# A change to a kernel

A Trainium2 kernel in Tile for eight cores. Each change is traced through the code before it is run; then its result is given, and at the end why.

## The inputs

From the reference program:

~~~python
kernel_name = 'mk_prb_d1_jaxref_r4_65530d'
_drawn_inputs = setup_float32
def setup_float32(seed: int=0):
    np.random.seed(seed)
    _w = jnp.asarray
    def _L0_attn_setup():
        import jax, jax.numpy as jnp
        import numpy as np
        B, S, D_MODEL, N_HEADS = (2, 512, 512, 16)
        HEAD_DIM = D_MODEL // N_HEADS
        ROPE_BASE = 10000.0
        def _rope_cos_sin(seq_len, head_dim, dtype):
            inv_freq = 1.0 / ROPE_BASE ** (jnp.arange(0, head_dim, 2, dtype=jnp.float32) / head_dim)
            t = jnp.arange(seq_len, dtype=jnp.float32)
            freqs = jnp.outer(t, inv_freq)
            emb = jnp.concatenate([freqs, freqs], axis=-1)
            return (jnp.cos(emb).astype(dtype), jnp.sin(emb).astype(dtype))
        def _rotate_half(x):
            half = x.shape[-1] // 2
            return jnp.concatenate([-x[..., half:], x[..., :half]], axis=-1)
        def _apply_rope(q, k):
            cos, sin = _rope_cos_sin(q.shape[2], q.shape[3], q.dtype)
            cos = cos[None, None]
            sin = sin[None, None]
            q = q * cos + _rotate_half(q) * sin
            k = k * cos + _rotate_half(k) * sin
            return (q, k)
        key = jax.random.key(0)
        kx, kq, kk, kv, ko = jax.random.split(key, 5)
        s = 1.0 / np.sqrt(D_MODEL)
        return {'x': jax.random.normal(kx, (B, S, D_MODEL), dtype=jnp.float32), 'Wq': jax.random.normal(kq, (D_MODEL, D_MODEL), dtype=jnp.float32) * s, 'Wk': jax.random.normal(kk, (D_MODEL, D_MODEL), dtype=jnp.float32) * s, 'Wv': jax.random.normal(kv, (D_MODEL, D_MODEL), dtype=jnp.float32) * s, 'Wo': jax.random.normal(ko, (D_MODEL, D_MODEL), dtype=jnp.float32) * s}
    _L0_attn_in = _L0_attn_setup()
    def _L0_ffn_setup():
        import jax, jax.numpy as jnp
        import numpy as np
        NUM_EXPERTS_PER_TOK = 2
        key = jax.random.key(0)
        k1, k2, k3, k4 = jax.random.split(key, 4)
        B, S, D, O, E = (4, 512, 512, 512, 8)
        x = jax.random.normal(k1, (B, S, D), dtype=jnp.float32)
        gate_w = jax.random.normal(k2, (E, D), dtype=jnp.float32) * (1.0 / np.sqrt(D))
        expert_w = jax.random.normal(k3, (E, O, D), dtype=jnp.float32) * (1.0 / np.sqrt(D))
        expert_b = jax.random.normal(k4, (E, O), dtype=jnp.float32) * 0.01
        return {'x': x, 'gate_w': gate_w, 'expert_w': expert_w, 'expert_b': expert_b}
    _L0_ffn_in = _L0_ffn_setup()
    _d = {'L0_attn_x': _L0_attn_in['x'], 'L0_attn_Wq': _L0_attn_in['Wq'], 'L0_attn_Wk': _L0_attn_in['Wk'], 'L0_attn_Wv': _L0_attn_in['Wv'], 'L0_attn_Wo': _L0_attn_in['Wo'], 'L0_ffn_gate_w': _L0_ffn_in['gate_w'], 'L0_ffn_expert_w': _L0_ffn_in['expert_w'], 'L0_ffn_expert_b': _L0_ffn_in['expert_b']}
    _x0 = _d['L0_attn_x']
    _d['L0_attn_x'] = jax.random.normal(jax.random.fold_in(jax.random.key(0), 1), (8, 512, 512), dtype=_x0.dtype)
    del _x0
    return _d
def setup_float32(seed=0):
    import zlib
    import numpy as np
    out = dict(_drawn_inputs(seed))
    spreads = {}
    factors = {'L0_ffn_expert_b': 8.0}
    for name, (base, spread) in spreads.items():
        noise = np.random.default_rng([zlib.crc32(name.encode()), seed]).standard_normal(out[name].shape)
        drawn = base * np.exp(spread * noise) if base else spread * noise
        out[name] = jnp.asarray(drawn.astype(out[name].dtype))
    for name, factor in factors.items():
        out[name] = (out[name] * factor).astype(out[name].dtype)
    return out
def setup_inputs():
    return {k: jnp.asarray(v).astype(jnp.bfloat16) for k, v in setup_float32(0).items()}
~~~

## The kernel

This version passes the check below.

~~~python
import numpy as np
from concourse import bass, mybir
from concourse.libnrt import (
    PhysicalAddress,
    get_dma_mask_from_physical,
    logical_to_physical_core_id,
)
DT = mybir.dt
BF = DT.bfloat16
FH = DT.float16
F32 = DT.float32
I32 = DT.int32
U16 = DT.uint16
AF = mybir.ActivationFunctionType
ALU = mybir.AluOpType
ET = mybir.EngineType
AX = mybir.AxisListType
S, D, H, HD, E = 512, 512, 16, 32, 8
C = 64
NT = S // 128
def input_shard_spec():
    return {"L0_attn_x": (("core_a", "core_b", "hbm"), None, None)}
def _rope_tables():
    import ml_dtypes
    inv = 1.0 / 10000.0 ** (np.arange(0, HD, 2, dtype=np.float32) / HD)
    fr = np.outer(np.arange(S, dtype=np.float32), inv)
    emb = np.concatenate([fr, fr], axis=-1).T
    sign = np.where(np.arange(HD) < HD // 2, -1.0, 1.0)[:, None]
    t = np.concatenate([np.tile(np.cos(emb), (4, 1)), np.tile(sign * np.sin(emb), (4, 1))], axis=1)
    return t.astype(ml_dtypes.bfloat16)
def _mats():
    import ml_dtypes
    before = np.triu(np.ones((128, 128), np.float32), 1)
    ones = np.ones((128, 128), np.float32)
    return np.concatenate([before, ones], axis=1).astype(ml_dtypes.bfloat16)
def _consts():
    import ml_dtypes
    io8 = np.tile(np.arange(E, dtype=np.float32), (128, 1))
    io64 = np.tile(np.arange(1, C + 1, dtype=np.float32), (128, 1))
    t = np.concatenate([_rope_tables().astype(np.float32), io8, io64], axis=1)
    return t.astype(ml_dtypes.bfloat16)
def _off():
    t = np.arange(E)[None, :] * 2 * C + np.arange(NT)[:, None] // 2 * C - 1
    return np.tile(t.reshape(1, NT * E), (128, 1)).astype(np.float32)
def _sel():
    import ml_dtypes
    return np.repeat(np.eye(E, dtype=np.float32), 128, axis=1).astype(ml_dtypes.bfloat16)
def kernel(tc, ins, outs):
    nc = tc.nc
    x_d = ins["L0_attn_x"]
    out = outs[0]
    v, sc, g, pe = nc.vector, nc.scalar, nc.gpsimd, nc.tensor
    d_mats = nc.inline_tensor(_mats())
    d_cst = nc.inline_tensor(_consts())
    d_sel = nc.inline_tensor(_sel())
    d_off = nc.inline_tensor(_off())
    keys_np = np.concatenate([np.tile(np.arange(S), (128, 1)), np.arange(128)[:, None] + 128 * np.arange(NT)[None, :]], axis=1)
    d_keys = nc.inline_tensor(keys_np.astype(np.float32))
    scale = 1.0 / float(np.sqrt(np.float32(HD)))
    with (
        tc.sbuf_pool(name="sb", bufs=1) as sb,
        tc.sbuf_pool(name="dn", bufs=1) as dn,
        tc.sbuf_pool(name="wk", bufs=2) as wk,
        tc.sbuf_pool(name="pTp", bufs=5) as pTp,
        tc.sbuf_pool(name="sw", bufs=1) as sw,
        tc.sbuf_pool(name="rq", bufs=8) as rq,
        tc.sbuf_pool(name="rp", bufs=8) as rp,
        tc.psum_pool(name="pss", bufs=2) as pss,
        tc.psum_pool(name="psv", bufs=1) as psv,
        tc.psum_pool(name="pso", bufs=3) as pso,
    ):
        every = sb.tile([128, E, NT, D], BF, name="every")
        x = sb.tile([128, NT, D], BF, name="x")
        xr = x_d[0].rearrange("(t p) d -> p t d", p=128)
        mats = sb.tile([128, 256], BF, name="mats")
        cst = sb.tile([128, 2 * S + E + C], BF, name="cst")
        sel = sb.tile([8, E, 128], BF, name="sel")
        gw = sb.tile([8, D], BF, name="gw")
        eb = sb.tile([40, D], BF, name="eb")
        wT = {}
        xT = dn.tile([128, 4, S], BF, name="xT", tag="0")
        def load(k, src):
            tag = {"Wq": "1", "Wk": "2", "Wv": "3"}.get(k)
            wT[k] = (dn if tag else sb).tile([128, 4, 512], BF, name="w" + str(k), tag=tag or "w" + str(k))
            nc.sync.dma_start_transpose(out=wT[k][:], in_=src)
        sc.preload_act_table_set("natural_log_exp_and_others")
        nc.sync.dma_start(out=x[:, 0:1], in_=xr[:, 0:1])
        nc.scalar.dma_start(out=x[:, 1:2], in_=xr[:, 1:2])
        nc.sync.dma_start(out=x[:, 2:3], in_=xr[:, 2:3])
        nc.scalar.dma_start(out=x[:, 3:4], in_=xr[:, 3:4])
        nc.scalar.dma_start(out=mats[:], in_=d_mats[:, :])
        load("Wq", ins["L0_attn_Wq"][:, :])
        load("Wk", ins["L0_attn_Wk"][:, :])
        nc.sync.dma_start(out=cst[:], in_=d_cst[:, :])
        nc.sync.dma_start(out=gw[:], in_=ins["L0_ffn_gate_w"][:, :])
        nc.sync.dma_start_transpose(out=xT[:], in_=x_d[0])
        load("Wv", ins["L0_attn_Wv"][:, :])
        off = sb.tile([128, NT, E], F32, name="off")
        nc.sync.dma_start(out=off[:].rearrange("p h e -> p (h e)"), in_=d_off[:, :])
        rows_d = tc.dram_tile([E * 2 * C, D], BF, name="rows_d")
        zero = sb.tile([128, 512], BF, name="zero")
        v.memset(zero[:].bitcast(F32), 0.0)
        nc.sync.dma_start(
            out=rows_d[:, :].rearrange("(p r) d -> p r d", r=8), in_=zero[:, None, :].to_broadcast([128, 8, D])
        )
        for h in range(2):
            nc.sync.dma_start(out=eb[32 * h : 32 * h + 8, :], in_=ins["L0_ffn_expert_b"][:, :])
        nc.sync.dma_start(out=sel[:].rearrange("p e m -> p (e m)"), in_=d_sel[:, :])
        for e in range(E):
            load(e, ins["L0_ffn_expert_w"][e])
        cos, sin = cst[:, 0:512], cst[:, 512:1024]
        io8 = cst[:, 2 * S : 2 * S + E]
        io64 = cst[:, 2 * S + E :]
        before, ones = (mats[:, 128 * k : 128 * k + 128] for k in range(2))
        warm = zero
        pw = pso.tile([128, S], F32, name="pw", tag="o")
        for k in range(8):
            pe.matmul(pw[:], lhsT=warm[:, 0:128], rhs=warm[:], start=True, stop=True)
        ident = sb.tile([128, 128], BF, name="ident")
        idn = ident[:]
        g.memset(idn, 1.0)
        g.affine_select(
            out=idn, in_=idn, pattern=[[-1, 128]], compare_op=ALU.is_equal, fill=0.0, base=0, channel_multiplier=1
        )
        tri = sb.tile([128, 128], BF, name="tri")
        g.memset(tri[:], 1.0)
        g.affine_select(
            out=tri[:], in_=tri[:], pattern=[[1, 128]], compare_op=ALU.is_ge, fill=0.0, base=0, channel_multiplier=-1
        )
        eps = sb.tile([128, 1], F32, name="eps")
        v.memset(eps[:], 1e-5)
        onef = sb.tile([128, 128], F32, name="onef")
        g.memset(onef[:], 1.0)
        xnT = sb.tile([128, 4, S], BF, name="xnT")
        xn = sb.tile([128, NT, D], BF, name="xn")
        st = sb.tile([128, NT, 6], F32, name="st")
        mv = sb.tile([128, NT, 2], F32, name="mv")
        rs = sb.tile([128, NT], F32, name="rs")
        nm = sb.tile([128, NT], F32, name="nm")
        def stats(t):
            v.bn_stats(st[:, t, :], x[:, t, :])
            v.bn_aggr(mv[:, t, :], st[:, t, :])
            sc.activation(rs[:, t : t + 1], mv[:, t, 1:2], AF.Ln, bias=eps[:])
            sc.activation(rs[:, t : t + 1], rs[:, t : t + 1], AF.Exp, scale=-0.5)
        def normalise(t):
            v.tensor_scalar(xn[:, t, :], x[:, t, :], mv[:, t, 0:1], rs[:, t : t + 1], op0=ALU.subtract, op1=ALU.mult)
            tp = pso.tile([128, 4, 128], BF, name="tp", tag="o")
            for d in range(4):
                pe.transpose(tp[:, d, :], xn[:, t, d * 128 : d * 128 + 128], idn)
            sc.activation(xnT[:, :, t * 128 : t * 128 + 128], tp[:], AF.Copy)
        gT = sb.tile([128, 4, 8], BF, name="gT")
        shp = [128, NT, E]
        L = sb.tile([128, NT, E], F32, name="L")
        top = sb.tile([128, NT, 8], F32, name="top")
        ti = sb.tile([128, NT, 8], U16, name="ti")
        w12 = sb.tile([128, 2, NT], F32, name="w12")
        e2 = sb.tile([128, NT], F32, name="e2")
        gs = sb.tile([128, E], F32, name="gs")
        wg = sb.tile([128, NT, E], BF, name="wg")
        oh = sb.tile([128, 2, NT, E], F32, name="oh")
        wgT = sb.tile([40, 2, 128], BF, name="wgT")
        wgs = sb.tile([8, S], BF, name="wgs")
        mk = sb.tile([128, NT, E], BF, name="mk")
        slot = sb.tile([128, NT, E], BF, name="slot")
        one = {i: sb.tile([128, E, C], BF, name="one%d" % i) for i in (2, 0)}
        Xs = [sb.tile([128, 4, E, 2 * C], BF, name="Xs%d" % p) for p in range(2)]
        ys = [sb.tile([128, E, D], BF, name="ys%d" % p) for p in range(2)]
        def gate_weights():
            tg = pso.tile([128, 4, 8], BF, name="tg", tag="o")
            for d in range(4):
                pe.transpose(tg[:, d, :], gw[:, d * 128 : d * 128 + 128], idn[0:8, 0:8])
            v.tensor_copy(gT[:], tg[:])
        def gate():
            pl = pso.tile([128, NT + 1, E], F32, name="pl", tag="o")
            for d in range(4):
                pe.matmul(pl[:, NT, :], lhsT=ones, rhs=gT[:, d, :], start=d == 0, stop=d == 3)
            for t in range(NT):
                for d in range(4):
                    pe.matmul(pl[:, t, :], lhsT=xT[:, d, t * 128 : t * 128 + 128], rhs=gT[:, d, :], start=d == 0, stop=d == 3)
            v.tensor_copy(gs[:], pl[:, NT, :])
            v.tensor_tensor(L[:], gs[:, None, :].to_broadcast(shp), nm[:, :, None].to_broadcast(shp), op=ALU.mult)
            v.tensor_tensor(L[:], L[:], pl[:, 0:NT, :], op=ALU.add)
            for t in range(NT):
                v.max(top[:, t, :], L[:, t, :])
            for t in range(NT):
                v.max_index(ti[:, t, :], top[:, t, :], L[:, t, :])
            for k in range(2):
                v.tensor_tensor(oh[:, k], io8[:, None, :].to_broadcast(shp), ti[:, :, k : k + 1].to_broadcast(shp), op=ALU.is_equal)
            v.tensor_tensor(mk[:], oh[:, 0], oh[:, 1], op=ALU.add)
        def place():
            pp = pso.tile([128, NT, E], F32, name="pp", tag="o")
            pe.matmul(pp[:].rearrange("p t e -> p (t e)"), lhsT=before, rhs=mk[:].rearrange("p t e -> p (t e)"), start=True, stop=True)
            v.scalar_tensor_tensor(slot[:], pp[:], 1.0, mk[:], op0=ALU.add, op1=ALU.mult)
        sh = [128, E, C]
        def mark(i):
            v.tensor_tensor(
                one[i][:],
                io64[:, None, :].to_broadcast(sh),
                slot[:, i, :, None].to_broadcast(sh),
                op=ALU.is_equal,
            )
        def differ():
            v.tensor_tensor(e2[:], top[:, :, 1], top[:, :, 0], op=ALU.subtract)
            v.tensor_tensor(e2[:], e2[:], rs[:], op=ALU.mult)
        def weigh():
            sc.activation(e2[:], e2[:], AF.Exp)
            v.tensor_scalar(w12[:, 0], e2[:], 1.0, None, op0=ALU.add)
            v.reciprocal(w12[:, 0], w12[:, 0])
            v.tensor_tensor(w12[:, 1], e2[:], w12[:, 0], op=ALU.mult)
            for k in range(2):
                v.tensor_tensor(oh[:, k], oh[:, k], w12[:, k, :, None].to_broadcast(shp), op=ALU.mult)
            v.tensor_tensor(wg[:], oh[:, 0], oh[:, 1], op=ALU.add)
        def dispatch_two(i, dd, engines):
            p, h = i % 2, i // 2
            pd = pss.tile([128, 2, E, C], F32, name="pd2", tag="s")
            for k in range(2):
                d = 2 * dd + k
                pe.matmul(
                    pd[:, k],
                    lhsT=xn[:, i, d * 128 : d * 128 + 128],
                    rhs=one[i][:],
                    start=True,
                    stop=True,
                )
            for k in range(2):
                (sc.copy if engines[k] == "a" else v.tensor_copy)(Xs[p][:, 2 * dd + k, :, h * C : h * C + C], pd[:, k])
        ad = sb.tile([128, NT, E], F32, name="ad")
        over = sb.tile([128, NT, E], F32, name="over")
        at4 = sb.tile([128, 2, NT, E], F32, name="at4")
        rowf = sb.tile([128, 2, NT], F32, name="rowf")
        row = sb.tile([128, 2, NT], I32, name="row")
        def slot_rows():
            v.tensor_tensor(ad[:], slot[:], off[:], op=ALU.add)
            v.tensor_scalar(over[:], slot[:], float(C), 65536.0, op0=ALU.is_gt, op1=ALU.mult)
        def token_rows():
            v.tensor_tensor(ad[:], ad[:], over[:], op=ALU.add)
            v.tensor_tensor(at4[:], oh[:], ad[:, None, :, :].to_broadcast([128, 2, NT, E]), op=ALU.mult)
            v.reduce_sum(rowf[:], at4[:], axis=AX.X)
            v.tensor_copy(row[:], rowf[:])
        scatters = []
        def scatter(i, k):
            put = g.indirect_dma_start(
                rows_d[:, :],
                bass.IndirectOffsetOnAxis(ap=row[:, k, i : i + 1], axis=0),
                xn[:, i, :],
                None,
                bounds_check=E * 2 * C - 1,
                oob_is_err=False,
            )
            for other in scatters:
                tc.declare_no_dep(put.ins, other, reason="different rows")
            scatters.append(put.ins)
        def gather(k):
            got = nc.sync.dma_start_transpose(
                out=Xs[1][:, :, 4 * k : 4 * k + 4, :].rearrange("p d e c -> p d (e c)"), in_=rows_d[k * 512 : k * 512 + 512, :]
            )
            for put in scatters:
                tc.add_manual_dep(
                    got.ins,
                    put.name,
                    mybir.DependencyInfo(mybir.DependencyClass.Sync, mybir.DependencyReason.DATA),
                    reason="reads the rows",
                )
        ys_d = [tc.dram_tile([E * 2 * C, D], BF, name="ys_d%d" % p) for p in range(2)]
        yt, dg = {}, {}
        def room(p):
            both = dn.tile([128, 2, 2, D], BF, name="yt%d" % p, tag="02"[p])
            g.memset(both[:].rearrange("p i k d -> p (i k d)").bitcast(F32), 0.0)
            for h in range(2):
                yt[p + 2 * h] = both[:, h]
        def diagonals():
            for i in (2, 0, 3, 1):
                for k in range(2):
                    dg[i, k] = sb.tile([128, 128], BF, name="dg%d%d" % (i, k))
                    g.tensor_scalar(dg[i, k][:], idn, w12[:, k, i : i + 1], None, op0=ALU.mult)
        def merge(i, po, cols=slice(0, D)):
            for k in range(2):
                pe.matmul(po[:, cols], lhsT=dg[i, k][:], rhs=yt[i][:, k, cols], start=False, stop=False)
        def store(p, e0, e1):
            nc.sync.dma_start(
                out=ys_d[p][e0 * 2 * C : e1 * 2 * C, :].rearrange("(e s) d -> s e d", s=2 * C), in_=ys[p][:, e0:e1, :]
            )
        def fetch(i, k):
            g.indirect_dma_start(
                yt[i][:, k, :],
                None,
                ys_d[i % 2][:, :],
                bass.IndirectOffsetOnAxis(ap=row[:, k, i : i + 1], axis=0),
                bounds_check=E * 2 * C - 1,
                oob_is_err=False,
            )
        def expert(p, e):
            py = pso.tile([128, D], F32, name="py", tag="o")
            for d in range(4):
                pe.matmul(py[:], lhsT=Xs[p][:, d, e, :], rhs=wT[e][:, d, :], start=d == 0, stop=d == 3)
            if (e % 2 == 0 or e > 4) if p else e in (2, 3, 5, 7):
                sc.activation(ys[p][:, e, :], py[:], AF.Copy)
            else:
                v.tensor_copy(ys[p][:, e, :], py[:])
        def gate_transposed():
            tw = pso.tile([40, 2, 128], BF, name="tw", tag="o")
            for t in range(NT):
                h = t // 2
                pe.transpose(tw[32 * h : 32 * h + 8, t % 2, :], wg[:, t, :], idn, tile_position=(0, 32 * h))
            for h in range(2):
                v.tensor_copy(wgT[32 * h : 32 * h + 8], tw[32 * h : 32 * h + 8])
        def bias(p, po, cols=slice(0, D), start=False):
            for h in range(2):
                rows = slice(32 * h, 32 * h + 8)
                pe.matmul(po[h][:, cols], lhsT=wgT[rows, p, :], rhs=eb[rows, cols], start=start, stop=False, tile_position=(32 * h, 0))
        def bias_even():
            for i in (2, 0):
                pos[i] = pso.tile([128, D], F32, name="po", tag="o")
            bias(0, [pos[0], pos[2]], start=True)
        def safe_gates():
            tw = pso.tile([8, S], BF, name="tws", tag="o")
            for t in range(NT):
                pe.transpose(tw[:, t * 128 : t * 128 + 128], wg[:, t, :], idn)
            v.tensor_copy(wgs[:], tw[:])
        qk = sb.tile([128, 4, 2, S], BF, name="qk")
        t12 = {}
        pqs = {}
        def rotations(z, oo):
            for b in range(2):
                pq = pqs[z, oo]
                qs = rq.tile([128, S], BF, name="qs")
                sc.activation(qs[:], pq[b], AF.Copy)
                g.tensor_tensor(qk[:, 2 * oo + b, z], qs[:], cos, op=ALU.mult)
                t12[z, 2 * oo + b] = qs
        halves = list(range(HD // 2, HD)) + list(range(HD // 2))
        def twist(z, o, engine=v):
            t2 = rp.tile([128, S], BF, name="t2")
            v.stream_shuffle(t2[:], t12[z, o][:], halves)
            engine.tensor_tensor(t2[:], t2[:], sin, op=ALU.mult)
            t12[z, o] = t2
        def q_product():
            for oo in range(2):
                pq = pss.tile([128, 2, S], F32, name="pq", tag="s")
                pqs[0, oo] = [pq[:, 0], pq[:, 1]]
            stats(0)
            stats(1)
            normalise(0)
            for t in range(NT):
                if t + 2 < NT:
                    stats(t + 2)
                if t + 1 < NT:
                    normalise(t + 1)
                ts = slice(t * 128, t * 128 + 128)
                for o in range(4):
                    for d in range(4):
                        pe.matmul(
                            pqs[0, o // 2][o % 2][:, ts],
                            lhsT=wT["Wq"][:, d, o * 128 : o * 128 + 128],
                            rhs=xnT[:, d, ts],
                            start=d == 0,
                            stop=d == 3,
                        )
            v.tensor_scalar(nm[:], mv[:, :, 0], -1.0, None, op0=ALU.mult)
        def k_product(oo):
            if oo:
                pq = pss.tile([128, 2, S], F32, name="pq", tag="s")
                pq = [pq[:, 0], pq[:, 1]]
            else:
                pq = [pso.tile([128, S], F32, name="pq", tag="o")[:] for _ in range(2)]
            for b in range(2):
                for d in range(4):
                    c0 = (2 * oo + b) * 128
                    pe.matmul(pq[b], lhsT=wT["Wk"][:, d, c0 : c0 + 128], rhs=xnT[:, d, :], start=d == 0, stop=d == 3)
            pqs[1, oo] = pq
        def rotate(z, o):
            v.tensor_tensor(qk[:, o, z], qk[:, o, z], t12[z, o][:], op=ALU.add)
        V = sb.tile([128, NT, H, HD + 1], BF, name="V")
        g.memset(V[:, :, :, HD : HD + 1], 1.0)
        def values(t):
            pv = pso.tile([128, D], F32, name="pv", tag="o")
            for d in range(4):
                pe.matmul(pv[:], lhsT=xnT[:, d, t * 128 : t * 128 + 128], rhs=wT["Wv"][:, d, :], start=d == 0, stop=d == 3)
            sc.activation(V[:, t, :, 0:HD], pv[:].rearrange("p (h d) -> p h d", d=HD), AF.Copy)
        mine = sb.tile([128, NT, D], BF, name="mine")
        sums = sb.tile([128, NT, H], F32, name="sums")
        aTs = sb.tile([128, NT, 4, 128], BF, name="aTs")
        ds = bass.ds
        def transposed(i, atf, d0=0, d1=4, engine="dve"):
            tpa = pso.tile([128, 4, 128], BF, name="tpa", tag="o")
            for d in range(d0, d1):
                pe.transpose(tpa[:, d, :], atf[:, d * 128 : d * 128 + 128], idn)
            if engine == "both":
                sc.copy(aTs[:, i, 0:2], tpa[:, 0:2])
                v.tensor_copy(aTs[:, i, 2:4], tpa[:, 2:4])
            else:
                v.tensor_copy(aTs[:, ds(i, 1), d0:d1], tpa[:, None, d0:d1])
        ats, pTs = {}, {}
        def flat(i):
            at, w = ats[i]
            return at[:, w].rearrange("p h d -> p (h d)")
        def scores(units, engine):
            blocks = [(i, q, j) for i, q in units for j in range(i)] + [(i, q, i) for i, q in units]
            n = 128 * len(blocks)
            m = 128 * len(units)
            ps = [pss.tile([128, 2, 512], F32, name="ps", tag="s") for _ in range(2)]
            for c, (i, q, j) in enumerate(blocks):
                for r in range(4):
                    p0 = 32 * r
                    pe.matmul(
                        ps[r // 2][:, r % 2, c * 128 : c * 128 + 128],
                        lhsT=qk[p0 : p0 + 32, q, 1, j * 128 : j * 128 + 128],
                        rhs=qk[p0 : p0 + 32, q, 0, i * 128 : i * 128 + 128],
                        start=True,
                        stop=True,
                        tile_position=(p0, 0),
                    )
            for k in range(2):
                pT = pTp.tile([128, 2, 512], BF, name="pT")
                sc.activation(pT[:, :, 0:n], ps[k][:, :, 0:n], AF.Exp, scale=scale)
                last = pT[:, :, n - m : n].rearrange("p r (b t) -> p r b t", t=128)
                if engine is g:
                    g.affine_select(
                        out=last,
                        in_=last,
                        pattern=[[0, 2], [0, m // 128], [1, 128]],
                        compare_op=ALU.is_ge,
                        fill=0.0,
                        base=0,
                        channel_multiplier=-1,
                    )
                else:
                    v.tensor_tensor(last, last, tri[:, None, None, :].to_broadcast([128, 2, m // 128, 128]), op=ALU.mult)
                for c, (i, q, j) in enumerate(blocks):
                    for r in range(2):
                        pTs[i, j, 4 * q + 2 * k + r] = pT[:, r, c * 128 : c * 128 + 128]
        av = psv.tile([128, 2, 4, HD + 1], F32, name="av")
        at2 = sb.tile([128, 2, H, HD], BF, name="at2")
        def mix(units):
            m = len(units)
            i0, q0 = units[0]
            same = units[-1][0] == i0
            for w, (i, q) in enumerate(units):
                if i not in ats:
                    at = wk.tile([128, 1, H, HD], BF, name="at") if same else at2
                    ats[i] = (at, 0 if same else w)
            for w, (i, q) in enumerate(units):
                for r in range(4):
                    for j in range(i + 1):
                        pe.matmul(
                            av[:, w, r, :],
                            lhsT=pTs[i, j, 4 * q + r],
                            rhs=V[:, j, 4 * q + r, :],
                            start=j == 0,
                            stop=j == i,
                        )
            h = slice(4 * q0, 4 * q0 + 4)
            t0 = {2: 0, 3: 2, 1: 3}[i0]
            if m == 1 or not same:
                at = ats[i0][0][:, 0:m, h, :]
                sm = sums[:, t0 : t0 + m, h, None]
            else:
                at = ats[i0][0][:, 0, 4 * q0 : 4 * q0 + 8, :].rearrange("p (w h) c -> p w h c", w=2)
                sm = sums[:, t0, 4 * q0 : 4 * q0 + 8, None].rearrange("p (w h) c -> p w h c", w=2)
            rc = wk.tile([128, 2, 4, 1], F32, name="rc")
            v.reciprocal(rc[:, 0:m], av[:, 0:m, :, HD : HD + 1])
            v.tensor_tensor(at, av[:, 0:m, :, 0:HD], rc[:, 0:m].to_broadcast([128, m, 4, HD]), op=ALU.mult)
            v.tensor_copy(sm, av[:, 0:m, :, HD : HD + 1])
        at_s = sw.tile([128, H, HD], BF, name="at_s")
        keys = sw.tile([128, S + NT], F32, name="keys")
        def safe_heads(i, o):
            for r in range(4):
                p0 = 32 * r
                h = o * 4 + r
                ps = pss.tile([128, 2, 512], F32, name="ps", tag="s")
                qh = sw.tile([32, 1, 128], BF, name="qh")
                kh = sw.tile([32, 1, S], BF, name="kh")
                sc.activation(qh[:], qk[p0 : p0 + 32, ds(o, 1), 0, ds(i * 128, 128)], AF.Copy)
                sc.activation(kh[:], qk[p0 : p0 + 32, ds(o, 1), 1, :], AF.Copy)
                pe.matmul(ps[:, 0, :], lhsT=qh[:, 0, :], rhs=kh[:, 0, :], start=True, stop=True)
                sf = sw.tile([128, 512], F32, name="sf")
                v.tensor_scalar(sf[:], keys[:, 0:S], keys[:, ds(i + S, 1)], -3.0e38, op0=ALU.is_gt, op1=ALU.mult)
                v.scalar_tensor_tensor(sf[:], ps[:, 0, :], scale, sf[:], op0=ALU.mult, op1=ALU.add)
                mx = sw.tile([128, 1], F32, name="mx")
                v.reduce_max(mx[:], sf[:], axis=AX.X)
                v.tensor_scalar(sf[:], sf[:], mx[:], None, op0=ALU.subtract)
                P = sw.tile([128, 512], BF, name="P")
                sc.activation(P[:], sf[:], AF.Exp)
                tpp = pso.tile([128, 4, 128], BF, name="tpp", tag="o")
                for j in range(NT):
                    pe.transpose(tpp[:, j, :], P[:, j * 128 : j * 128 + 128], idn)
                PT = sw.tile([128, 4, 128], BF, name="PT")
                v.tensor_copy(PT[:], tpp[:])
                av = pso.tile([128, 1, HD + 1], F32, name="avs", tag="o")
                for j in range(NT):
                    pe.matmul(
                        av[:, 0, :],
                        lhsT=PT[:, j, :],
                        rhs=V[:, j, ds(h, 1), :].rearrange("p a c -> p (a c)"),
                        start=j == 0,
                        stop=j == NT - 1,
                    )
                rc = sw.tile([128, 1], F32, name="rcs")
                v.reciprocal(rc[:], av[:, 0, HD : HD + 1])
                v.tensor_scalar(at_s[:, ds(h, 1), :], av[:, :, 0:HD], rc[:], None, op0=ALU.mult)
        pos = {}
        def dense(i):
            po = pso.tile([128, D], F32, name="po", tag="o")
            for e in range(E):
                pb = pso.tile([128, 128], F32, name="pb", tag="o")
                pe.matmul(pb[:], lhsT=sel[:, e, :], rhs=wgs[:, ds(i * 128, 128)], start=True, stop=True)
                wb = sw.tile([128, 128], BF, name="wb")
                sc.activation(wb[:], pb[:], AF.Copy)
                xe = sw.tile([128, 4, 128], BF, name="xe")
                v.tensor_tensor(xe[:], xnT[:, :, ds(i * 128, 128)], wb[:, None, :].to_broadcast([128, 4, 128]), op=ALU.mult)
                for d in range(4):
                    pe.matmul(po[:], lhsT=xe[:, d, :], rhs=wT[e][:, d, :], start=e == 0 and d == 0, stop=False)
            return po
        def outgoing(i, c0, c1, po, added):
            dst = mine[:, ds(i, 1), c0:c1]
            if added == "act":
                sc.activation(dst, po[:, None, c0:c1], AF.Copy)
            elif added:
                v.tensor_copy(dst, po[:, None, c0:c1])
            else:
                v.tensor_tensor(dst, po[:, None, c0:c1], x[:, ds(i, 1), c0:c1], op=ALU.add)
        def wo(i, po, cols=slice(0, D)):
            for d in range(4):
                lhsT = aTs[:, ds(i, 1), d, :].rearrange("p a t -> p (a t)")
                pe.matmul(po[:, cols], lhsT=lhsT, rhs=wT["Wo"][:, d, cols], start=False, stop=d == 3)
        def complete(i, po=None):
            slow = po is not None
            if slow:
                pe.matmul(po[:], lhsT=wgs[:, ds(i * 128, 128)], rhs=eb[0:8, :], start=False, stop=False)
            else:
                po = pos[i]
            if not slow:
                merge(i, po)
            wo(i, po)
            for c in range(0, D, 256):
                outgoing(i, c, c + 256, po, False)
        pieces = [(2, 0, 256), (2, 256, 512), (0, 0, 512), (3, 0, 256), (3, 256, 512), (1, 0, 256), (1, 256, 512)]
        def send_pieces(ks):
            for arm in tc.SwitchCoreId([ET.Pool, ET.SP], n=128):
                r = arm.logical % 8
                base = arm.logical - r
                phys = [logical_to_physical_core_id(base + q, arm.node_id_4) for q in range(8)]
                if r == 0 and 0 in ks:
                    cc.wait_entry_barrier(synchronizes=[every[:]])
                for k in ks:
                    i, c0, c1 = pieces[k]
                    recv = cc.sems[k]
                    if r == 0:
                        own = {0: (0, 1), 1: (), 4: (4, 5), 5: (6,), 6: ()}.get(k, (k,))
                        for j in own:
                            t, a0, a1 = pieces[j]
                            nc.sync.dma_start(out=out[0, t * 128 : t * 128 + 128, a0:a1], in_=mine[:, t, a0:a1])
                        inc = sum(bin(get_dma_mask_from_physical(phys[q], phys[0])).count("1") for q in range(1, 8))
                        cc.wait_inc(recv, inc, acquire=[every[:, :, i, c0:c1]])
                        o_i = out[:, i * 128 : i * 128 + 128, c0:c1].rearrange("b p d -> p b d")
                        nc.sync.dma_start(out=o_i[:, 1:8], in_=every[:, 1:8, i, c0:c1])
                    else:
                        pa = PhysicalAddress.from_phys(phys[0])
                        cc.remote_dma(
                            every[:, r, i, c0:c1],
                            mine[:, i, c0:c1],
                            remote_sem=recv,
                            pid=pa.pnc,
                            routing_id=pa.rid,
                            dma_engine_mask=get_dma_mask_from_physical(phys[r], phys[0]),
                        )
        group = [list(range(8))]
        flag = sb.tile([128, 1], F32, name="flag")
        flags = sb.tile([128, 8, 1], F32, name="flags")
        ri = sb.tile([128, 1], I32, name="ri")
        def check():
            ok = sb.tile([128, NT * H], F32, name="ok")
            oks = sb.tile([128, 1], F32, name="oks")
            sf = sums[:].rearrange("p t h -> p (t h)")
            v.tensor_scalar(ok[:], sf, 1e-25, None, op0=ALU.is_ge)
            v.scalar_tensor_tensor(ok[:], sf, 1e25, ok[:], op0=ALU.is_le, op1=ALU.mult)
            v.reduce_sum(oks[:], ok[:], axis=AX.X)
            most = sb.tile([128, 1], F32, name="most")
            v.reduce_max(most[:], slot[:].rearrange("p t e -> p (t e)"), axis=AX.X)
            v.tensor_scalar(most[:], most[:], float(C), None, op0=ALU.is_le)
            v.tensor_tensor(oks[:], oks[:], most[:], op=ALU.mult)
            pc = pso.tile([128, 1], F32, name="pc", tag="o")
            pe.matmul(pc[:], lhsT=onef[:], rhs=oks[:], start=True, stop=True)
            v.tensor_scalar(flag[:], pc[:], float(128 * NT * H) - 0.5, None, op0=ALU.is_lt)
        cc = None
        with tc.manual_schedule(engines={ET.PE, ET.Pool, ET.DVE, ET.Activation, ET.SP}):
            q_product()
            gate_weights()
            rotations(0, 0)
            twist(0, 0)
            twist(0, 1)
            rotations(0, 1)
            twist(0, 2, g)
            k_product(0)
            gate()
            rotations(1, 0)
            k_product(1)
            rotations(1, 1)
            place()
            mark(2)
            slot_rows()
            rotate(0, 0)
            values(0)
            twist(1, 0)
            dispatch_two(2, 0, "aa")
            mark(0)
            values(1)
            dispatch_two(2, 1, "aa")
            rotate(1, 0)
            dispatch_two(0, 0, "aa")
            values(2)
            differ()
            token_rows()
            twist(1, 1)
            rotate(0, 1)
            twist(0, 3)
            scatter(1, 0)
            scatter(1, 1)
            scatter(3, 0)
            scatter(3, 1)
            gather(0)
            dispatch_two(0, 1, "aa")
            weigh()
            values(3)
            rotate(1, 1)
            twist(1, 2)
            steps = [((2, q), (0, q)) for q in range(4)] + [((3, q),) for q in range(4)]
            steps += [((1, 0), (1, 1)), ((1, 2), (1, 3))]
            fill = [(4, expert, (0, 0)), (0, rotate, (0, 2)), (4, expert, (0, 1)), (0, rotate, (1, 2))]
            fill += [(4, expert, (0, 2)), (0, twist, (1, 3)), (0, rotate, (0, 3)), (0, rotate, (1, 3))]
            fill += [(4, expert, (0, 3)), (0, store, (0, 0, 4)), (0, room, (0,)), (0, room, (1,)), (0, diagonals, ()), (4, expert, (0, 4))]
            fill += [(4, expert, (0, 5)), (4, expert, (0, 6)), (4, expert, (0, 7)), (1, gate_transposed, ())]
            done = 0.0
            n = len(steps)
            def step(u, after):
                scores(steps[u], g if u < 2 else v)
                after()
                if u:
                    mix(steps[u - 1])
            def early(u):
                nonlocal done
                while fill and done < 7.0 * u + 7:
                    c, f, a = fill.pop(0)
                    f(*a)
                    done += c
            for u in range(5):
                step(u, lambda: early(u))
            assert not fill
            gather(1)
            store(0, 4, 8)
            load("Wo", ins["L0_attn_Wo"][:, :])
            for i in (2, 0):
                for k in range(2):
                    fetch(i, k)
            step(5, lambda: [expert(1, e) for e in range(3)])
            transposed(2, flat(2))
            transposed(0, flat(0))
            g.memset(every[:, 0, 0, 0:2].bitcast(F32), 0.0)
        with (
            tc.collective(replica_groups=group, shared_outs=[every[:], flags[:]], sems=NT + 4) as cc,
            tc.manual_schedule(engines={ET.PE, ET.Pool, ET.DVE, ET.Activation, ET.SP}),
        ):
            scores(steps[6], v)
            for e in (3, 4, 5):
                expert(1, e)
            store(1, 0, 6)
            mix(steps[5])
            bias_even()
            complete(2)
            expert(1, 6)
            expert(1, 7)
            store(1, 6, 8)
            send_pieces((0, 1))
            scores(steps[7], v)
            mix(steps[6])
            complete(0)
            for k in range(2):
                fetch(3, k)
            scores(steps[8], v)
            mix(steps[7])
            send_pieces((2,))
            for k in range(2):
                fetch(1, k)
            scores(steps[9], v)
            transposed(3, flat(3))
            mix(steps[8])
            po1, po3 = [], []
            cols = [slice(256 * k, 256 * k + 256) for k in range(2)]
            for k in range(2):
                po1.append(pso.tile([128, D], F32, name="po", tag="o"))
                if k:
                    po3.append(pss.tile([128, 2, D], F32, name="po3", tag="s")[:, 0])
                else:
                    po3.append(pso.tile([128, D], F32, name="po", tag="o"))
                bias(1, [po1[k], po3[k]], cols[k], start=True)
                pe.matmul(po1[k][:, cols[k]], lhsT=idn, rhs=x[:, 1, cols[k]], start=False, stop=False)
            mix(steps[9])
            for k in range(2):
                merge(3, po3[k], cols[k])
                wo(3, po3[k], cols[k])
                outgoing(3, cols[k].start, cols[k].stop, po3[k], False)
            transposed(1, flat(1), 0, 4, "both")
            for k in range(2):
                merge(1, po1[k], cols[k])
                wo(1, po1[k], cols[k])
                outgoing(1, cols[k].start, cols[k].stop, po1[k], "act" if k else "dve")
            check()
            send_pieces((3, 4, 5, 6))
            cc.remote_dma_broadcast_einops(flags[:], flag[:], remote_sem=cc.sems[NT + 3], repeat="R p f -> S p R f")
            cc.wait_inc(cc.sems[NT + 3], 16, acquire=[flags[:]])
            v.reduce_sum(flag[:], flags[:].rearrange("p r f -> p (r f)"), axis=AX.X)
            v.tensor_copy(ri[:], flag[:])
        rv = nc.values_load(ri[0:1, 0:1], min_val=0, max_val=8)
        with tc.If(rv > 0):
            nc.sync.dma_start(out=keys[:], in_=d_keys[:, :])
            safe_gates()
            with tc.For_i(0, NT, 1) as i:
                with tc.For_i(0, 4, 1) as o:
                    safe_heads(i, o)
                transposed(i, at_s[:].rearrange("p h d -> p (h d)"))
                complete(i, dense(i))
            with tc.collective(replica_groups=group, shared_outs=[every[:]], sems=1) as cc2:
                cc2.remote_dma_broadcast_einops(every[:], mine[:], remote_sem=cc2.sems[0], repeat="R p t d -> S p R t d")
                cc2.wait_inc(cc2.sems[0], 16, acquire=[every[:]])
            nc.sync.dma_start(out=out.rearrange("b (t p) d -> p b t d", p=128), in_=every[:])
~~~

## The check

Each version is built for the chip and then run in the instruction-level simulator with its race detector on. The run must end, and the outputs must be finite and agree with the reference within bounds. A version can fail by a data race, a semaphore race, a deadlock, NaN or inf, wrong values, a read of memory that it has not written, or a refusal by the build. The simulator fills memory that was never written with NaN and refuses most reads of bytes that still belong to an earlier tile. Tile gives a tile its slot at its first write; tiles of one tag take their slots in the order in which the code first writes them, while other ready work may be reordered; a deadlock over slots is found when the kernel is built. The race detector takes semaphore waits and drains, with what follows from them, as order. Queue order serves between TensorE's matmuls and transposes, except in the row-tile case below; on another engine it does not order a compute instruction's write after an earlier compute instruction's read, whatever the distance. It also counts as data races, when nothing orders them, two engines on one PSUM bank and 32-partition quadrant, reads included; two matmuls from different row tiles of one tiling mode into one bank and quadrant; and two Pool instructions in which different Q7 cores both read or both write the same 16 partitions, the cores being counted from each operand's start partition. A wait on an engine's compute instruction covers its earlier compute instructions. Most reads of SBUF or PSUM bytes last written under another tensor's name are refused, padding included.

## Change 1, to the kernel above

~~~diff
--- before.py
+++ after.py
@@ -275,7 +275,7 @@
                     g.tensor_scalar(dg[i, k][:], idn, w12[:, k, i : i + 1], None, op0=ALU.mult)
         def merge(i, po, cols=slice(0, D)):
             for k in range(2):
-                pe.matmul(po[:, cols], lhsT=dg[i, k][:], rhs=yt[i][:, k, cols], start=False, stop=False)
+                pe.matmul(po[:, cols], lhsT=dg[i, k][:], rhs=yt[i][:, k, cols], start=False, stop=k == 1)
         def store(p, e0, e1):
             nc.sync.dma_start(
                 out=ys_d[p][e0 * 2 * C : e1 * 2 * C, :].rearrange("(e s) d -> s e d", s=2 * C), in_=ys[p][:, e0:e1, :]
@@ -293,7 +293,10 @@
             py = pso.tile([128, D], F32, name="py", tag="o")
             for d in range(4):
                 pe.matmul(py[:], lhsT=Xs[p][:, d, e, :], rhs=wT[e][:, d, :], start=d == 0, stop=d == 3)
-            if (e % 2 == 0 or e > 4) if p else e in (2, 3, 5, 7):
+            if (p, e) == (1, 7):
+                sc.copy(ys[p][:, e, 0:288], py[:, 0:288])
+                v.tensor_copy(ys[p][:, e, 288:D], py[:, 288:D])
+            elif e in (0, 2, 4) if p else e in (2, 3, 5, 7):
                 sc.activation(ys[p][:, e, :], py[:], AF.Copy)
             else:
                 v.tensor_copy(ys[p][:, e, :], py[:])
@@ -393,7 +396,7 @@
         def flat(i):
             at, w = ats[i]
             return at[:, w].rearrange("p h d -> p (h d)")
-        def scores(units, engine):
+        def scores(units, engine, later=False):
             blocks = [(i, q, j) for i, q in units for j in range(i)] + [(i, q, i) for i, q in units]
             n = 128 * len(blocks)
             m = 128 * len(units)
@@ -409,9 +412,18 @@
                         stop=True,
                         tile_position=(p0, 0),
                     )
+            pt = []
             for k in range(2):
                 pT = pTp.tile([128, 2, 512], BF, name="pT")
+                pt.append(pT)
                 sc.activation(pT[:, :, 0:n], ps[k][:, :, 0:n], AF.Exp, scale=scale)
+                for c, (i, q, j) in enumerate(blocks):
+                    for r in range(2):
+                        pTs[i, j, 4 * q + 2 * k + r] = pT[:, r, c * 128 : c * 128 + 128]
+                if not later:
+                    mask(pT, n, m, engine)
+            return lambda: [mask(pT, n, m, engine) for pT in pt]
+        def mask(pT, n, m, engine):
                 last = pT[:, :, n - m : n].rearrange("p r (b t) -> p r b t", t=128)
                 if engine is g:
                     g.affine_select(
@@ -425,9 +437,6 @@
                     )
                 else:
                     v.tensor_tensor(last, last, tri[:, None, None, :].to_broadcast([128, 2, m // 128, 128]), op=ALU.mult)
-                for c, (i, q, j) in enumerate(blocks):
-                    for r in range(2):
-                        pTs[i, j, 4 * q + 2 * k + r] = pT[:, r, c * 128 : c * 128 + 128]
         av = psv.tile([128, 2, 4, HD + 1], F32, name="av")
         at2 = sb.tile([128, 2, H, HD], BF, name="at2")
         def mix(units):
@@ -518,19 +527,19 @@
                 v.tensor_copy(dst, po[:, None, c0:c1])
             else:
                 v.tensor_tensor(dst, po[:, None, c0:c1], x[:, ds(i, 1), c0:c1], op=ALU.add)
-        def wo(i, po, cols=slice(0, D)):
+        def wo(i, po, cols=slice(0, D), last=False):
             for d in range(4):
                 lhsT = aTs[:, ds(i, 1), d, :].rearrange("p a t -> p (a t)")
-                pe.matmul(po[:, cols], lhsT=lhsT, rhs=wT["Wo"][:, d, cols], start=False, stop=d == 3)
+                pe.matmul(po[:, cols], lhsT=lhsT, rhs=wT["Wo"][:, d, cols], start=False, stop=last and d == 3)
         def complete(i, po=None):
             slow = po is not None
             if slow:
                 pe.matmul(po[:], lhsT=wgs[:, ds(i * 128, 128)], rhs=eb[0:8, :], start=False, stop=False)
             else:
                 po = pos[i]
+            wo(i, po, last=slow)
             if not slow:
                 merge(i, po)
-            wo(i, po)
             for c in range(0, D, 256):
                 outgoing(i, c, c + 256, po, False)
         pieces = [(2, 0, 256), (2, 256, 512), (0, 0, 512), (3, 0, 256), (3, 256, 512), (1, 0, 256), (1, 256, 512)]
@@ -578,9 +587,11 @@
             v.reduce_max(most[:], slot[:].rearrange("p t e -> p (t e)"), axis=AX.X)
             v.tensor_scalar(most[:], most[:], float(C), None, op0=ALU.is_le)
             v.tensor_tensor(oks[:], oks[:], most[:], op=ALU.mult)
-            pc = pso.tile([128, 1], F32, name="pc", tag="o")
-            pe.matmul(pc[:], lhsT=onef[:], rhs=oks[:], start=True, stop=True)
-            v.tensor_scalar(flag[:], pc[:], float(128 * NT * H) - 0.5, None, op0=ALU.is_lt)
+            return oks
+        def raise_flag(oks):
+            pc = pss.tile([128, 2, 512], F32, name="pc", tag="s")[:, 0, 0:1]
+            pe.matmul(pc, lhsT=onef[:], rhs=oks[:], start=True, stop=True)
+            v.tensor_scalar(flag[:], pc, float(128 * NT * H) - 0.5, None, op0=ALU.is_lt)
         cc = None
         with tc.manual_schedule(engines={ET.PE, ET.Pool, ET.DVE, ET.Activation, ET.SP}):
             q_product()
@@ -659,33 +670,36 @@
             tc.collective(replica_groups=group, shared_outs=[every[:], flags[:]], sems=NT + 4) as cc,
             tc.manual_schedule(engines={ET.PE, ET.Pool, ET.DVE, ET.Activation, ET.SP}),
         ):
-            scores(steps[6], v)
-            for e in (3, 4, 5):
-                expert(1, e)
-            store(1, 0, 6)
-            mix(steps[5])
+            expert(1, 3)
+            expert(1, 4)
+            store(1, 0, 5)
+            mask6 = scores(steps[6], v, True)
+            expert(1, 5)
+            expert(1, 6)
+            store(1, 5, 7)
+            mask6()
             bias_even()
             complete(2)
-            expert(1, 6)
             expert(1, 7)
-            store(1, 6, 8)
+            store(1, 7, 8)
             send_pieces((0, 1))
-            scores(steps[7], v)
+            mix(steps[5])
+            mask7 = scores(steps[7], v, True)
             mix(steps[6])
+            mask7()
             complete(0)
             for k in range(2):
                 fetch(3, k)
-            scores(steps[8], v)
+            mask8 = scores(steps[8], v, True)
             mix(steps[7])
+            transposed(3, flat(3))
+            mask8()
             send_pieces((2,))
             for k in range(2):
                 fetch(1, k)
-            scores(steps[9], v)
-            transposed(3, flat(3))
-            mix(steps[8])
             po1, po3 = [], []
             cols = [slice(256 * k, 256 * k + 256) for k in range(2)]
-            for k in range(2):
+            def half(k):
                 po1.append(pso.tile([128, D], F32, name="po", tag="o"))
                 if k:
                     po3.append(pss.tile([128, 2, D], F32, name="po3", tag="s")[:, 0])
@@ -693,19 +707,27 @@
                     po3.append(pso.tile([128, D], F32, name="po", tag="o"))
                 bias(1, [po1[k], po3[k]], cols[k], start=True)
                 pe.matmul(po1[k][:, cols[k]], lhsT=idn, rhs=x[:, 1, cols[k]], start=False, stop=False)
+                wo(3, po3[k], cols[k])
+            half(0)
+            mask9 = scores(steps[9], v, True)
+            mix(steps[8])
+            half(1)
+            mask9()
             mix(steps[9])
             for k in range(2):
                 merge(3, po3[k], cols[k])
-                wo(3, po3[k], cols[k])
                 outgoing(3, cols[k].start, cols[k].stop, po3[k], False)
             transposed(1, flat(1), 0, 4, "both")
+            send_pieces((3, 4))
+            oks = check()
+            for k in range(2):
+                wo(1, po1[k], cols[k])
+            raise_flag(oks)
+            cc.remote_dma_broadcast_einops(flags[:], flag[:], remote_sem=cc.sems[NT + 3], repeat="R p f -> S p R f")
             for k in range(2):
                 merge(1, po1[k], cols[k])
-                wo(1, po1[k], cols[k])
                 outgoing(1, cols[k].start, cols[k].stop, po1[k], "act" if k else "dve")
-            check()
-            send_pieces((3, 4, 5, 6))
-            cc.remote_dma_broadcast_einops(flags[:], flag[:], remote_sem=cc.sems[NT + 3], repeat="R p f -> S p R f")
+            send_pieces((5, 6))
             cc.wait_inc(cc.sems[NT + 3], 16, acquire=[flags[:]])
             v.reduce_sum(flag[:], flags[:].rearrange("p r f -> p (r f)"), axis=AX.X)
             v.tensor_copy(ri[:], flag[:])
~~~

### Trace

1. The diff, hunk by hunk.
 - `merge`: `stop` becomes true on k == 1.
 - `expert`: (1,7) is split over Activation and DVE, columns 0:288 and 288:512 of one `py` bank. For p == 1 Activation otherwise keeps e in (0, 2, 4).
 - `scores`/`mask`: the causal multiply moves to a closure, and the `pTs` entries are recorded before masking (tag `pT`, 5 slots).
 - `wo`/`complete`: `wo` now precedes `merge`, and `stop` moves.
 - `check`/`raise_flag`: `pc` moves from tag `o` (3 slots) to tag `s` (2 slots).
 - Main section: experts, stores, `mix(steps[5])`, scores, halves and sends are reordered. `send_pieces((3, 4, 5, 6))` becomes `send_pieces((3, 4))` and `send_pieces((5, 6))`, with the token-tile-1 output work between them.

2. Accumulation groups. In `complete(2)`, `bias_even` starts both banks, `wo(2)` adds four products, and `merge` adds two with the stop on the last. In the slow path, `dense` opens, the bias adds, and `wo(..., last=slow)` stops at d == 3. For tile 3, bias, `wo` and `merge` come in that order. For tile 1, bias, identity, `wo`, `merge`. Only the bias carries `start=True`, so no later clear falls on a partial sum. The Trainium skill says `last_mm` has no observable effect, and each group still ends in one stop before it is read.

3. Split evacuation of `py` for (1,7). Could Activation and DVE read one bank at once? The two reads are of one tile, `py[:, 0:288]` and `py[:, 288:D]`, and Tile serializes any same-bank pair of two engines within a tensor. Operands are legal: both engines read PSUM and write bf16 to SBUF. The written ranges of `ys[1][:, 7]` join at 288 and cover 512. `store(1, 7, 8)` follows both writes.

4. Store coverage. `store(1, 0, 5)`, `store(1, 5, 7)` and `store(1, 7, 8)` cover experts 0 to 7. Experts 0–2 were written at `step(5, ...)`, 3–4 before the first store, 5–6 before the second. The first fetch from `ys_d[1]` is `fetch(3, k)`, after all three.

5. The `pT` slots. Step u makes tiles 2u and 2u+1, and tile n needs tile n−5 released.
 - Step 6: tiles 12 and 13 follow 7 (step 3) and 8 (step 4). `mix(steps[4])` ran inside `step(5, ...)`, so both are free.
 - Step 7: tiles 14 and 15 follow 9 (step 4) and 10 (step 5). `mix(steps[5])` stands just before `scores(steps[7], v, True)`.
 - Step 8: 16 and 17 follow 11 and 12, and `mix(steps[6])` precedes.
 - Step 9: 18 and 19 follow 13 and 14, and `mix(steps[7])` precedes.
 No wait on a slot points forward in the code.

6. Is any pT read unmasked? mask6 precedes mix 6, mask7 precedes mix 7, mask8 precedes mix 8, `mask9()` precedes `mix(steps[9])`. Each closure holds its own `pt` list, with its own n and m. The recorded slices name the same tile that is masked in place, so the matmuls depend on the masking write.

7. Tag `o`. After `bias_even`, `pos[2]` and `pos[0]` take two slots. `complete(2)` frees one, and `py` of (1,7) has room. After `complete(0)` both are free, then `transposed(3)` takes one and returns it. `half(0)` takes `po1[0]` and `po3[0]`, `half(1)` takes `po1[1]`: three live. `transposed(1)` needs a fourth, and the loop that ends with `outgoing(3, ...)` has released `po3[0]` before it. `pc` no longer asks for `o`.

8. Tag `s`. Scores 9 take both slots, and their exponentials are issued before `half(1)`. `po3[1]` takes one after that release and `pc` the other. The slice `[:, 0, 0:1]` is a [128, 1] fp32 matmul output within one bank. No cycle appears.

9. Attention readiness. `transposed(3, flat(3))` follows `mix(steps[7])`, so all four head groups of tile 3 exist. `wo(3)` in both halves reads `aTs[:, 3]` after that. `check()` follows `mix(steps[9])`, so `sums` is complete, and `oks` is returned to `raise_flag`.

10. The split send. What does `send_pieces((3, 4))` read on each arm? On a sending core, k = 3 and 4 read `mine[:, 3, 0:256]` and `mine[:, 3, 256:512]`, both written by `outgoing(3, ...)` before it. On core r == 0 the reads go through

 `own = {0: (0, 1), 1: (), 4: (4, 5), 5: (6,), 6: ()}.get(k, (k,))`

 For k = 3 the default gives (3,). For k = 4 it gives (4, 5). So j = 5 unpacks `pieces[5] = (1, 0, 256)` and issues `nc.sync.dma_start(out=out[0, 128:256, 0:256], in_=mine[:, 1, 0:256])`.

11. Who has written `mine[:, 1, 0:256]` by then? `outgoing(2)`, `outgoing(0)` and `outgoing(3)` write token tiles 2, 0 and 3. The only other fast-path writer is `outgoing(1, cols[k].start, ...)`, and it now stands after `send_pieces((3, 4))`, `check`, `wo(1)`, `raise_flag` and `merge(1)`. In the removed order, both `outgoing(1)` calls preceded the single send of (3, 4, 5, 6), which is what the (4, 5) grouping counted on.

12. Could a dependency hold the DMA until the later write? Tile traces in program order, so a read traced before a write makes the write wait on the read. The DMA therefore takes its bytes before `outgoing(1)` stores them. `mine` is one `bufs=1` tile of its own name, and nothing initialised its tile-1 rows. The simulator holds NaN there.

13. Does a later copy repair it? `send_pieces((5, 6))` on core 0 uses own[5] = (6,) and own[6] = (). Piece 5 is never stored again, and the remote data goes to `out[:, ...][1:8]`, not batch row 0. The slow path would rewrite `out`, but it runs only when the flag sum is positive, and the read has already taken place.

14. Other order around the flag. `flag` is broadcast after `raise_flag` wrote it, and the wait on `cc.sems[NT + 3]` stays ahead of the reduction. `recv` semaphores 0 to 6 keep one use each. Nothing earlier than the piece-5 read looks faulty.

15. Weighing. Groups, slots, masks and stores close. The one certain fault is the DMA of `mine[:, 1, 0:256]` on core 0 at k = 4, ahead of its only writer on every schedule. It reads memory never written. The forecast is a failure as a read of unwritten memory.

Verdict before the run: it reads memory that it has not written, or goes out of bounds (chance of passing: 4 in 100).

### Result

The version read memory that it had not written, or went out of bounds.

~~~text
concourse.bass_interp.WorkerFailure: Worker process crashed during simulation: 1 (exit code 1)
Worker 1 raised RuntimeError: Attempt to read data for sbuf tensor mine_233 (id: 63) accessed memory that's uninitialized
~~~

## Trying a fix

Steps 10 and 11 name the fault: `mine_233` is tile `mine`, whose piece 5 is read at k = 4. Id 63 names no logical core. Storing pieces 5 and 6 at k = 5 keeps the early send.

~~~diff
--- before.py
+++ after.py
@@ -555,5 +555,5 @@
                     recv = cc.sems[k]
                     if r == 0:
-                        own = {0: (0, 1), 1: (), 4: (4, 5), 5: (6,), 6: ()}.get(k, (k,))
+                        own = {0: (0, 1), 1: (), 5: (5, 6), 6: ()}.get(k, (k,))
                         for j in own:
                             t, a0, a1 = pieces[j]
~~~

At k = 4 core 0 now stores only piece 4, which `outgoing(3, ...)` wrote. Pieces 5 and 6 are stored at k = 5, after both `outgoing(1, ...)` calls, and all seven pieces are stored exactly once. No semaphore, slot or remote count changes. The remaining risk is a second fault that the crash hid, such as a race in the reordered PSUM work or in the earlier flag broadcast; the trace closes those points. Chance of passing: 88 in 100.

The patched version passed the check.

The run confirms that core 0's own copy of piece 5 at k = 4 was the fault, and no second one appeared; the patched version was not run on a chip. The patch cures it: the read now follows its writer. The early send of pieces 3 and 4 and the rest of the change stay, and only the local copy of piece 5 moves, to k = 5. The reordered parts passed together, so no hunk is proven alone.

## Why change 1 failed

The rule that decides the case comes from the code and the check: a read traced before its only fast-path writer cannot wait for it, and the simulator refuses most reads of SBUF that was never written, this DMA's read of `mine` among them. Before the change, `send_pieces((3, 4, 5, 6))` stood after both `outgoing(1)` calls, which protected the same table.

A chip would be harmed, though this is not run: the code lets stale SBUF reach `out[0, 128:256, 0:256]`, and on the fast path no later DMA rewrites it.

The trace in hindsight. The forecast was right. Step 10 decided it by expanding `own` for k = 4; steps 11 to 13 closed it with the writers of `mine`, the trace order and the missing second store.

Step 2 is false in "Only the bias carries `start=True`": `dense` also starts its group, with `start=e == 0 and d == 0`, and there the bias matmul has `start=False`. Its conclusion stands, because each group opens once. Step 15 calls `outgoing(1, ...)` the only writer of `mine[:, 1, 0:256]`; that holds for the fast path alone, as step 11 says, since `complete(i, dense(i))` in the slow path writes it too, also after the DMA.

The slot counts of steps 5, 7 and 8 recount correctly. The patched version differs from the failing one only in `own`, so its run settles the doubts of steps 3 to 9 and 14 for the simulator.

To carry over. When one batched send is split and producers move between the parts, expand every table that groups items by key, and check that each item read at a key has been written before that part.
